# Expert phase: gate/up products computed already transposed from DVE-staged weights, with the routing weight applied at the output copy

A Trainium2 kernel in raw Bass, reviewed for correctness before it was run.

## The reference

~~~python
import numpy as np
import jax
import jax.numpy as jnp
def _softmax(x, axis=-1):
    return jax.nn.softmax(x, axis=axis)
def _gelu(x):
    return jax.nn.gelu(x, approximate=True)
def _silu(x):
    return jax.nn.silu(x)
def _sigmoid(x):
    return jax.nn.sigmoid(x)
def _layernorm(x, axis=-1, eps=1e-05):
    m = jnp.mean(x, axis=axis, keepdims=True)
    v = jnp.var(x, axis=axis, keepdims=True)
    return (x - m) / jnp.sqrt(v + eps)
def _scatter_add(tgt, idx, src, axis=0):
    return tgt.at[idx].add(src)
def _segment_sum(src, seg, n):
    return jax.ops.segment_sum(src, seg, n)
kernel_name = 'mk_seq_postln_d1_jaxref_r4_1978d0'
def setup_inputs(seed: int=0):
    np.random.seed(seed)
    _w = jnp.asarray
    def _L0_attn_setup():
        import jax, jax.numpy as jnp
        import numpy as np
        import math
        B, S, DM, H = (4, 1024, 256, 16)
        HD = DM // H
        key = jax.random.key(seed)
        ks = jax.random.split(key, 5)
        def xavier(k, shape):
            bound = math.sqrt(6.0 / (shape[0] + shape[1]))
            return jax.random.uniform(k, shape, jnp.float32, -bound, bound)
        return {'x': jax.random.normal(ks[0], (B, S, DM), jnp.float32), 'Wq': xavier(ks[1], (DM, DM)), 'Wk': xavier(ks[2], (DM, DM)), 'Wv': xavier(ks[3], (DM, DM)), 'Wfc': xavier(ks[4], (DM, DM))}
    _L0_attn_in = _L0_attn_setup()
    def _L0_ffn_setup():
        import jax, jax.numpy as jnp
        import numpy as np
        from jax import lax
        B, S, H = (2, 256, 256)
        I = 128
        E = 32
        TOP_K = 4
        N_GROUP = 4
        TOPK_GROUP = 2
        SCALE = 2.5
        N_SHARED = 2
        SH_I = I * N_SHARED
        def _route(tokens, router_weight, router_bias):
            logits = tokens.astype(jnp.float32) @ router_weight.astype(jnp.float32).T
            scores = jax.nn.sigmoid(logits)
            sfc = scores + router_bias[None, :]
            T = tokens.shape[0]
            grp = sfc.reshape(T, N_GROUP, E // N_GROUP)
            group_scores = lax.top_k(grp, 2)[0].sum(-1)
            _, gidx = lax.top_k(group_scores, TOPK_GROUP)
            gmask = jax.nn.one_hot(gidx, N_GROUP, dtype=sfc.dtype).sum(1)
            smask = jnp.broadcast_to(gmask[:, :, None], (T, N_GROUP, E // N_GROUP)).reshape(T, E)
            tmp = jnp.where(smask > 0, sfc, 0.0)
            _, topk_idx = lax.top_k(tmp, TOP_K)
            topk_w = jnp.take_along_axis(scores, topk_idx, axis=1)
            topk_w = topk_w / (topk_w.sum(-1, keepdims=True) + 1e-20)
            topk_w = topk_w * SCALE
            return (topk_idx, topk_w)
        key = jax.random.key(seed)
        ks = jax.random.split(key, 10)
        std = 0.02
        return {'hidden_states': jax.random.normal(ks[0], (B, S, H), jnp.float32), 'router_weight': jax.random.normal(ks[1], (E, H), jnp.float32) * std, 'router_bias': jnp.zeros((E,), jnp.float32), 'gate_w': jax.random.normal(ks[2], (E, I, H), jnp.float32) * std, 'up_w': jax.random.normal(ks[3], (E, I, H), jnp.float32) * std, 'down_w': jax.random.normal(ks[4], (E, H, I), jnp.float32) * std, 'shared_gate_w': jax.random.normal(ks[5], (SH_I, H), jnp.float32) * std, 'shared_up_w': jax.random.normal(ks[6], (SH_I, H), jnp.float32) * std, 'shared_down_w': jax.random.normal(ks[7], (H, SH_I), jnp.float32) * std}
    _L0_ffn_in = _L0_ffn_setup()
    _d = {'L0_attn_x': _L0_attn_in['x'], 'L0_attn_Wq': _L0_attn_in['Wq'], 'L0_attn_Wk': _L0_attn_in['Wk'], 'L0_attn_Wv': _L0_attn_in['Wv'], 'L0_attn_Wfc': _L0_attn_in['Wfc'], 'L0_ffn_router_weight': _L0_ffn_in['router_weight'], 'L0_ffn_router_bias': _L0_ffn_in['router_bias'], 'L0_ffn_gate_w': _L0_ffn_in['gate_w'], 'L0_ffn_up_w': _L0_ffn_in['up_w'], 'L0_ffn_down_w': _L0_ffn_in['down_w'], 'L0_ffn_shared_gate_w': _L0_ffn_in['shared_gate_w'], 'L0_ffn_shared_up_w': _L0_ffn_in['shared_up_w'], 'L0_ffn_shared_down_w': _L0_ffn_in['shared_down_w']}
    _x0 = _d['L0_attn_x']
    _d['L0_attn_x'] = jax.random.normal(jax.random.fold_in(jax.random.key(seed), 1), (4, 1024, 256), dtype=_x0.dtype)
    del _x0
    return _d
def reference(L0_attn_x, L0_attn_Wq, L0_attn_Wk, L0_attn_Wv, L0_attn_Wfc, L0_ffn_router_weight, L0_ffn_router_bias, L0_ffn_gate_w, L0_ffn_up_w, L0_ffn_down_w, L0_ffn_shared_gate_w, L0_ffn_shared_up_w, L0_ffn_shared_down_w):
    def _L0_attn_ref(x, Wq, Wk, Wv, Wfc):
        import jax, jax.numpy as jnp
        import numpy as np
        import math
        B, S, DM, H = (4, 1024, 256, 16)
        HD = DM // H
        b, s, dm = x.shape
        h, hd = (H, dm // H)
        Q = (x @ Wq.T).reshape(b, s, h, hd)
        K = (x @ Wk.T).reshape(b, s, h, hd)
        V = (x @ Wv.T).reshape(b, s, h, hd)
        scores = jnp.einsum('bshd,bstd->bsht', Q, K) / math.sqrt(hd)
        attn = jax.nn.softmax(scores, axis=-1)
        out = jnp.einsum('bsht,bstd->bshd', attn, V).reshape(b, s, dm)
        return out @ Wfc.T
    def _L0_ffn_ref(hidden_states, router_weight, router_bias, gate_w, up_w, down_w, shared_gate_w, shared_up_w, shared_down_w):
        import jax, jax.numpy as jnp
        import numpy as np
        from jax import lax
        B, S, H = (2, 256, 256)
        I = 128
        E = 32
        TOP_K = 4
        N_GROUP = 4
        TOPK_GROUP = 2
        SCALE = 2.5
        N_SHARED = 2
        SH_I = I * N_SHARED
        def _route(tokens, router_weight, router_bias):
            logits = tokens.astype(jnp.float32) @ router_weight.astype(jnp.float32).T
            scores = jax.nn.sigmoid(logits)
            sfc = scores + router_bias[None, :]
            T = tokens.shape[0]
            grp = sfc.reshape(T, N_GROUP, E // N_GROUP)
            group_scores = lax.top_k(grp, 2)[0].sum(-1)
            _, gidx = lax.top_k(group_scores, TOPK_GROUP)
            gmask = jax.nn.one_hot(gidx, N_GROUP, dtype=sfc.dtype).sum(1)
            smask = jnp.broadcast_to(gmask[:, :, None], (T, N_GROUP, E // N_GROUP)).reshape(T, E)
            tmp = jnp.where(smask > 0, sfc, 0.0)
            _, topk_idx = lax.top_k(tmp, TOP_K)
            topk_w = jnp.take_along_axis(scores, topk_idx, axis=1)
            topk_w = topk_w / (topk_w.sum(-1, keepdims=True) + 1e-20)
            topk_w = topk_w * SCALE
            return (topk_idx, topk_w)
        tokens = hidden_states.reshape(-1, H)
        topk_idx, topk_w = _route(tokens, router_weight, router_bias)
        gate_vals = jax.nn.silu(jnp.einsum('th,eih->tei', tokens, gate_w))
        up_vals = jnp.einsum('th,eih->tei', tokens, up_w)
        hidden_vals = gate_vals * up_vals
        expert_out = jnp.einsum('tei,ehi->teh', hidden_vals, down_w)
        sel = jnp.take_along_axis(expert_out, topk_idx[:, :, None], axis=1)
        mixed = (sel * topk_w[:, :, None].astype(sel.dtype)).sum(1)
        mixed = mixed.reshape(hidden_states.shape)
        sg = jax.nn.silu(jnp.einsum('bsh,ih->bsi', hidden_states, shared_gate_w))
        su = jnp.einsum('bsh,ih->bsi', hidden_states, shared_up_w)
        shared = jnp.einsum('bsi,hi->bsh', sg * su, shared_down_w)
        return mixed + shared
    x = L0_attn_x
    x = _layernorm(x + _L0_attn_ref(x, L0_attn_Wq, L0_attn_Wk, L0_attn_Wv, L0_attn_Wfc), axis=-1)
    x = _layernorm(x + _L0_ffn_ref(x, L0_ffn_router_weight, L0_ffn_router_bias, L0_ffn_gate_w, L0_ffn_up_w, L0_ffn_down_w, L0_ffn_shared_gate_w, L0_ffn_shared_up_w, L0_ffn_shared_down_w), axis=-1)
    return x
_drawn_inputs = setup_inputs
def setup_inputs(seed=0):
    import zlib
    import numpy as np
    out = dict(_drawn_inputs(seed))
    spreads = {'L0_ffn_router_bias': (0.0, 0.51)}
    factors = {'L0_ffn_router_weight': 4.564,
     'L0_ffn_gate_w': 3.824,
     'L0_ffn_up_w': 3.778,
     'L0_ffn_down_w': 3.778,
     'L0_ffn_shared_gate_w': 3.405,
     'L0_ffn_shared_up_w': 3.363,
     'L0_ffn_shared_down_w': 3.368}
    for name, (base, spread) in spreads.items():
        noise = np.random.default_rng([zlib.crc32(name.encode()), seed]).standard_normal(out[name].shape)
        drawn = base * np.exp(spread * noise) if base else spread * noise
        out[name] = jnp.asarray(drawn.astype(out[name].dtype))
    for name, factor in factors.items():
        out[name] = (out[name] * factor).astype(out[name].dtype)
    return out
~~~

## The kernel before

This version passed the check below.

Parts that the change does not touch are left out, as marked.

~~~python
from contextlib import ExitStack
import concourse.bass as bass
from concourse import mybir
F32 = mybir.dt.float32
BF16 = mybir.dt.bfloat16
U32 = mybir.dt.uint32
I32 = mybir.dt.int32
ALU = mybir.AluOpType
ACT = mybir.ActivationFunctionType
AX = mybir.AxisListType.X
P = 128
NTOK, DM = 4096, 256
NT = NTOK // P
KC = DM // P
NH = 16
HD = DM // NH
NE, EI = 32, 128
TOPK, NGROUP = 4, 4
GSZ = NE // NGROUP
SHI = 256
SCALE = 2.5
EPS = 1e-5
CT = 512
CH = NTOK // CT
TPC = CT // P
SLOT = 8
GRP = CT // SLOT
QB, KB = 2, 4
HALF = 2
SUP = GRP // 4 // HALF
ZWAYS = 4
GB = (2, 0)
ROW = DM + 8
ID, WT = DM, DM + 1
FILL_ACT, FILL_SP = 10, 20
QUAD = 4
MAXTILES = NTOK * TOPK // P + NE - 1
EBITS = 5
assert NE == 1 << EBITS
SLOTS = 2 * P
PADS = SLOTS + SLOTS // QUAD
REGION = NTOK + P
XROWS = NE * REGION + QUAD * P
NOWHERE = 1 << 18
# ... lines 45 to 47 left out
def build(nc, xT, x, wqkv, wfc, wr, rbias, wsgu, wsd, wgu, wd, out):
    xs = nc.dram_tensor("expert_rows", [XROWS, ROW], F32).ap()
    z = nc.dram_tensor("pick_rows", [TOPK * NTOK, DM], F32).ap()
    q_slots = nc.dram_tensor("q_slots", [CH, SLOT, DM, GRP], F32).ap()
    k_slots = nc.dram_tensor("k_slots", [CH, SLOT, DM, GRP], F32).ap()
    v_slots = nc.dram_tensor("v_slots", [CH, SLOT, DM, GRP], F32).ap()
    o_slots = nc.dram_tensor("o_slots", [CH, SLOT, DM, GRP], F32).ap()
    with ExitStack() as ctx:
        def sb(name, shape, dt=F32):
            return ctx.enter_context(nc.sbuf_tensor(name, shape, dt))
        def bank(name):
            return ctx.enter_context(nc.psum_tensor(name, [P, 512], F32))
        def sem(name):
            return ctx.enter_context(nc.semaphore(name))
        def over(tensor, at, *shape):
            size = 1
            for n in shape:
# ... lines 65 to 98 left out
        PT = over(wgu_sb, 14336, HALF, 512)
        O_sb = over(wgu_sb, 15360, HD * GRP)
        xT_sb = [over(wd_sb, i * 1024, KC, CT) for i in range(2)]
        QT = over(wd_sb, 2048, KC, CT)
        KT = over(wd_sb, 3072, KC, CT)
        VT = over(wd_sb, 4096, KC, CT)
        OT = [over(wd_sb, 5120 + i * 1024, KC, CT) for i in range(2)]
        WD_EARLY, GU_EARLY = 5120 // DM, 6144 // (KC * 2 * EI)
# ... lines 107 to 149 left out
        ntile_u = sb("ntile_u", [P, NE], U32)
        ntile = sb("ntile", [P, NE])
        tend = sb("tend", [P, NE])
        ones_e = sb("ones_e", [P, NE])
        past = sb("past", [P, 2, NE])
        pend = sb("pend", [P, 2, NE])
        slot_e = sb("slot_e", [P, 2])
        slot_first = sb("slot_first", [P, 2])
        slot_k = sb("slot_k", [P, 2])
        slot_row = sb("slot_row", [P, 4])
        region0 = sb("region0", [P, NE])
        tab = sb("tab", [1, PADS + NE + 8], I32)
        pack = [sb(f"pack{i}", [1, SLOTS // QUAD]) for i in range(2)]
        packed = sb("packed", [1, SLOTS // QUAD], U32)
        before = sb("before", [1, SLOTS // QUAD], U32)
        quadf = sb("quadf", [P, 1], U32)
        ids = [sb(f"ids{i}", [P, 2], U32) for i in range(2)]
        meta = [sb(f"meta{i}", [P, 2, 2]) for i in range(2)]
        xtT = [over(prod, i * 2 * DM, 2 * KC * P) for i in range(2)]
        chT = over(prod, 4 * DM, 2 * P)
        y_sb = [over(prod, (5 + 2 * i) * DM, 2, DM) for i in range(2)]
        xt = [over(prod, 9 * DM + i * 2 * ROW, 2, ROW) for i in range(2)]
        cth = [over(prod, 9 * DM + 4 * ROW + i * 2 * EI, 2, EI) for i in range(2)]
        cgth = over(prod, 9 * DM + 4 * ROW + 4 * EI, 2, EI)
        ch = over(prod, 9 * DM + 4 * ROW + 6 * EI, 2, EI)
        zt = [over(wgu_sb, i * TPC * TOPK * DM, TPC * TOPK, DM).rearrange("p (t k) c -> p t k c", k=TOPK)
              for i in range(ZWAYS)]
        o2 = [over(wd_sb, i * TPC * DM, TPC, DM) for i in range(2)]
        banks = [bank(f"bank{i}") for i in range(8)]
        tr_ps = banks[3]
        SEMS = """xT_loaded0 xT_loaded1 x_loaded0 x_loaded1 qkv_w small_w big_w consts pads cast zeros bits masks
        q_wr k_wr v_wr o_wr q_rd k_rd v_rd o_rd
        proj_ready evac s_ready smax qk_shift exp_ready p_sum p_rec p_norm pT ptx_ready o_ready o_copied
        y_ready res_ready st mvs veps_ready rstd_ready x1_ready
        x1T_ps x1T_copied logits_ready eneg_ready gu_ready th_ready gth_ready hs_ready sd_ready sx_ready
        route onehot_ready idw_ready staged rank_ready rk pos_ready scat0 scat1 scat2 scat3
        b tabT tab_ready filled_act filled_sp filled_pool
        xt0 xt1 cX_ps cX_copied cmeta ids_ready cgu_ps cth_ready cgth_ready ch_ready chT_ps chT_copied cy_ps cy_copied
        yscat0 yscat1
        d_a d_ps dst_ready dmv_ready dveps_ready drstd_ready dnm_ready o2_ready stored0 stored1""".split()
        S = {name: sem(name) for name in SEMS}
        xT_loaded = [S["xT_loaded0"], S["xT_loaded1"]]
        x_loaded = [S["x_loaded0"], S["x_loaded1"]]
        scattered = [S[f"scat{i}"] for i in range(TPC)]
        xt_loaded = [S["xt0"], S["xt1"]]
        y_scattered = [S["yscat0"], S["yscat1"]]
        z_loaded = [[sem(f"z_loaded{i}_{t}") for t in range(TPC)] for i in range(ZWAYS)]
        stored = [S[f"stored{i}"] for i in range(2)]
        NSMALL = 5 * 16
        NCONST = 13
        NBIG = 5
        QUADS = PADS + NE
        block = ctx.enter_context(nc.Block())
        def wait_apart(eng, semaphore, value):
            goal = value if isinstance(value, int) else eng.snap(eng.to_reg(value))
            eng.wait_ge(S["consts"], NCONST)
            eng.wait_ge(semaphore, goal)
        def n_quads(eng):
            eng.wait_ge(S["tab_ready"], 1)
            return eng.value_load(tab[0:1, QUADS:QUADS + 1], min_val=NTOK * TOPK // P // QUAD - 2,
                                  max_val=(MAXTILES + QUAD - 1) // QUAD - 2) + 2
        def fill_padding(eng, first, last, filled):
            with eng.Fori(first, last) as e:
                row = eng.value_load(tab[0:1, bass.ds(e + PADS, 1)], min_val=0, max_val=XROWS - P)
                eng.dma_start(xs[bass.ds(row, P), :], pad_rows[:, :]).then_inc(filled, 16)
        def slot_rows(dram, n):
            return dram[n].rearrange("t r g -> r t g")
        @block.sync
        def _(sp):
            def load_xT(n):
                if n >= 2:
                    sp.wait_ge(S["proj_ready"], 6 * (n - 1))
                sp.dma_start(xT_sb[n % 2][:, :, :], xT[n * P:(n + 1) * P, :].rearrange("p (k t) -> p k t", k=KC))\
                    .then_inc(xT_loaded[n % 2], 16)
            def load_x(n):
                if n >= 2:
                    sp.wait_ge(S["res_ready"], 2 * (n - 1))
                sp.dma_start(x_sb[n % 2][:, :, :],
                             x[n * CT:(n + 1) * CT, :].rearrange("(k p) c -> p k c", p=P))\
                    .then_inc(x_loaded[n % 2], 16)
# ... lines 230 to 281 left out
            for s in range(CH + 2):
                a, p, q = s, s - 1, s - 2
                if s == CH:
                    sp.wait_ge(S["v_wr"], 64 * CH)
                    sp.wait_ge(S["proj_ready"], 6 * CH)
                    sp.dma_start(wd_sb[:, 0:WD_EARLY * DM], wd[:, 0:WD_EARLY * DM]).then_inc(S["big_w"], 16)
                    sp.wait_ge(S["s_ready"], 2 * CH)
                    width = GU_EARLY * KC * 2 * EI
                    sp.dma_start(wgu_sb[:, 0:width], wgu[:, 0:width]).then_inc(S["big_w"], 16)
                if chunk(q):
                    write_o(q)
# ... lines 293 to 307 left out
            half = (GU_EARLY + 10) * KC * 2 * EI
            sp.dma_start(wgu_sb[:, width:half], wgu[:, width:half]).then_inc(S["big_w"], 16)
            sp.dma_start(wgu_sb[:, half:], wgu[:, half:]).then_inc(S["big_w"], 16)
            sp.wait_ge(S["y_ready"], 2 * CH)
            sp.dma_start(wd_sb[:, WD_EARLY * DM:NE * DM], wd[:, WD_EARLY * DM:NE * DM])\
                .then_inc(S["big_w"], 16)
            quads = n_quads(sp)
            fill_padding(sp, FILL_ACT, FILL_SP, S["filled_sp"])
# ... lines 316 to 319 left out
            sp.wait_ge(S["filled_pool"], 16 * (NE - FILL_SP))
            sp.wait_ge(S["pads"], 16 * QUAD)
            def load_rows(pair, par, first):
                if not first:
                    sp.wait_ge(S["cX_ps"], 2 * pair + par - 1)
                    sp.wait_ge(S["cmeta"], 2 * pair + par - 1)
                for j in range(2):
                    row = sp.value_load(tab[0:1, bass.ds(pair * QUAD + 2 * par + j, 1)],
                                        min_val=0, max_val=XROWS - P)
                    sp.dma_start(xt[par][:, j, :], xs[bass.ds(row, P), :]).then_inc(xt_loaded[par], 16)
            load_rows(0, 0, True)
            load_rows(0, 1, True)
# ... lines 332 to 334 left out
            for par in range(2):
                sp.wait_ge(y_scattered[par], quads * 32)
            for g in range(CH):
                if g >= ZWAYS:
# ... lines 339 to 345 left out
        def _(pool):
            pool.memset(V2, 0.0).then_inc(S["zeros"], 1)
            pool.memset(Q2, 0.0).then_inc(S["zeros"], 1)
            pool.memset(ident[:, :], 1.0).then_inc(S["consts"], 1)
            pool.memset(before_b[:, :], 1.0).then_inc(S["consts"], 1)
            pool.memset(ones_b[:, :], 1.0).then_inc(S["consts"], 1)
# ... lines 352 to 377 left out
            def expand(p, hf):
# ... lines 379 to 381 left out
                for t2 in range(QB):
                    pool.tensor_scalar(PTx[:, hf, :, t2 * NH:(t2 + 1) * NH],
                                       PT[:, hf, :].rearrange("p (i m) -> p i m", m=NH),
                                       t2_mask[:, t2:t2 + 1], None, ALU.mult).then_inc(S["ptx_ready"], 1)
            def scatter_rows(e):
                pool.wait_ge(S["pos_ready"], e + 1)
# ... lines 388 to 405 left out
            def scatter_y(pair, par):
                wait_apart(pool, S["ids_ready"], pair * 2 + par + 1)
                wait_apart(pool, S["cy_copied"], pair * 2 + par + 1)
                for j in range(2):
                    pool.indirect_dma_start(
                        z, bass.IndirectOffsetOnAxis(ap=ids[par][:, j:j + 1], axis=0),
                        y_sb[par][:, j, :], None, bounds_check=TOPK * NTOK - 1,
                        oob_is_err=False).then_inc(y_scattered[par], 16)
            with pool.Fori(0, quads) as quad:
                scatter_y(quad, 0)
                scatter_y(quad, 1)
            for g in range(CH):
# ... lines 418 to 420 left out
                pool.tensor_tensor(drstd[g % 2][:, :], dveps[g % 2][:, :], neg_half[:, :], ALU.pow)\
                    .then_inc(S["drstd_ready"], 1)
        def quads_with_ends(eng, quads, body):
            body(0, 0, False, True)
            body(0, 1, True, True)
# ... lines 426 to 431 left out
        def _(act):
# ... lines 433 to 441 left out
            def stage_rows(e):
                act.wait_ge(S["x1_ready"], TPC * (e + 1))
                act.wait_ge(S["idw_ready"], 2 * e + 2)
                for i in range(TPC):
                    if e:
                        act.wait_ge(scattered[i], 16 * TOPK * e)
                    act.activation(stage[:, i, :, 0:DM],
                                   x1[e % 2][:, i, :].unsqueeze(1).broadcast_to([P, TOPK, DM]), ACT.Copy)
                    act.activation(stage[:, i, :, ID:ID + 2], idw[:, i, :, :], ACT.Copy).then_inc(S["staged"], 1)
            def evacuate(a):
                for j, (dst, landed) in enumerate(((QT, "q_wr"), (QT, "q_wr"), (KT, "k_wr"), (KT, "k_wr"))):
                    act.wait_ge(S["proj_ready"], 6 * a + j + 1)
                    if a and j % 2 == 0:
                        act.wait_ge(S[landed], 32 * a)
                    act.activation(dst[:, j % 2, :], banks[j % 2][:, :], ACT.Copy).then_inc(S["evac"], 1)
                for j in range(2):
                    act.wait_ge(S["proj_ready"], 6 * a + j + 5)
                    if a and j == 0:
                        act.wait_ge(S["v_wr"], 64 * a)
                    act.activation(VT[:, j, :].rearrange("p (s q g) -> p s q g", s=SLOT, q=4),
                                   banks[j][:, :].rearrange("p (q s g) -> p s q g", s=SLOT, q=4),
                                   ACT.Copy).then_inc(S["evac"], 1)
            def copy_o(p):
                for hf in range(HALF):
# ... lines 466 to 469 left out
                    act.activation(to[:, hf, :, :, :],
                                   banks[4 + hf][:, :].rearrange("p (i c d) -> p i c d", c=4, d=HD), ACT.Copy)\
                        .then_inc(S["o_copied"], 1)
            def shared_inputs(b):
                for k in range(KC):
                    act.wait_ge(S["x1T_ps"], KC * b + k + 1)
                    if b:
                        act.wait_ge(S["gu_ready"], 2 * b)
                    act.activation(x1T_sb[:, k, :], banks[2 + k][:, :], ACT.Copy).then_inc(S["x1T_copied"], 1)
                act.wait_ge(S["logits_ready"], b + 1)
                if b:
                    act.wait_ge(S["onehot_ready"], b)
                act.activation(eneg[:, :], banks[6][:, 0:TPC * NE], ACT.Exp, scale=-1.0).then_inc(S["eneg_ready"], 1)
                for f in range(2):
                    act.wait_ge(S["gu_ready"], 2 * b + f + 1)
                    if b:
                        act.wait_ge(S["hs_ready"], 2 * b - 1 + f)
                    act.activation(th[:, f, :], banks[GB[f]][:, :], ACT.Tanh, scale=0.5).then_inc(S["th_ready"], 1)
            for s in range(CH + 4):
                a, p, q, b, e = s, s - 1, s - 2, s - 3, s - 4
# ... lines 490 to 493 left out
                if chunk(q):
                    copy_o(q)
                if chunk(e):
                    stage_rows(e)
                if chunk(a) and s != 1:
                    evacuate(a)
                if chunk(b):
                    shared_inputs(b)
            act.wait_ge(S["tab_ready"], 1)
            fill_padding(act, 0, FILL_ACT, S["filled_act"])
            quads = n_quads(act)
            def copy_xT(n, par):
                act.wait_ge(S["cX_ps"], n + 1)
                if not (isinstance(n, int) and n < 2):
                    act.wait_ge(S["cgu_ps"], n - 1)
                act.activation(xtT[par][:, :], banks[2][:, :], ACT.Copy).then_inc(S["cX_copied"], 1)
            def copy_y(n, par, old):
                act.wait_ge(S["cy_ps"], n + 1)
                if old is not None:
                    act.wait_ge(y_scattered[par], old)
                act.activation(y_sb[par][:, :, :], banks[6 + par][:, :], ACT.Copy)\
                    .then_inc(S["cy_copied"], 1)
            def pairs(quad, par, has_prev, has_next):
                n = quad * 2 + par
                if has_next:
                    copy_xT(n + 1, 1 - par)
                act.wait_ge(S["cgu_ps"], n + 1)
                act.activation(cth[par][:, :, :],
                               banks[par][:, :].rearrange("p (j f) -> p j f", j=2)[:, :, 0:EI],
                               ACT.Tanh, scale=0.5).then_inc(S["cth_ready"], 1)
                if has_prev:
                    first = isinstance(n, int) and n < 3
                    copy_y(n - 1, 1 - par, None if first else (quad * 32 if par else quad * 32 - 32))
            copy_xT(0, 0)
            quads_with_ends(act, quads, pairs)
            copy_y(quads * 2 - 1, 1, quads * 32 - 32)
            for g in range(CH):
                act.wait_ge(S["dnm_ready"], g + 1)
                if g >= 2:
                    act.wait_ge(stored[g % 2], 16 * (g // 2))
                for t in range(TPC):
                    last = act.activation(o2[g % 2][:, t, :],
                                          banks[2 * (g % 4) + t // 2][:, (t % 2) * DM:(t % 2 + 1) * DM],
                                          ACT.Identity, bias=dnm[g % 2][:, t:t + 1], scale=drstd[g % 2][:, t:t + 1])
                last.then_inc(S["o2_ready"], 1)
                act.wait_ge(S["o2_ready"], g + 1)
                act.dma_start(out[g * CT:(g + 1) * CT, :].rearrange("(t p) c -> p t c", p=P), o2[g % 2][:, :, :])\
                    .then_inc(stored[g % 2], 16)
# ... lines 542 to 544 left out
        def _(pe):
            pe.wait_ge(S["qkv_w"], 16)
            def mm(dst, lhsT, rhs, k, n):
                return pe.matmul(dst, lhsT, rhs, start=(k == 0), stop=(k == n - 1))
            def out_project(b):
                pe.wait_ge(S["o_rd"], 32 * (b + 1))
# ... lines 551 to 553 left out
                for i in range(TPC):
                    for k in range(KC):
                        last = mm(banks[i // 2][:, (i % 2) * DM:(i % 2 + 1) * DM],
                                  OT[b % 2][:, k, i * P:(i + 1) * P], wfc_sb[:, k, :], k, KC)
                    if i % 2:
# ... lines 559 to 643 left out
            def gates(b):
# ... lines 645 to 653 left out
                for f in range(2):
                    for u in range(2):
                        at = u * SHI + f * P
                        for k in range(KC):
                            last = mm(banks[GB[f] + u][:, :], wsgu_sb[:, k, at:at + P], x1T_sb[:, k, :], k, KC)
                    last.then_inc(S["gu_ready"], 1)
            for s in range(CH + 4):
# ... lines 661 to 672 left out
                if chunk(e):
                    shared_down(e)
                    count_picks(e)
                if chunk(a) and s != 1:
                    project(a)
                if chunk(b):
                    turn(b)
                    gates(b)
            pe.wait_ge(S["b"], BSTEPS)
            for c in range(4):
                last = pe.transpose(tr_ps[0:1, c * P:(c + 1) * P], slot_row[:, c:c + 1], ident[:, :])
            last.then_inc(S["tabT"], 1)
            pe.wait_ge(S["big_w"], 16 * NBIG)
            quads = n_quads(pe)
            def transposes(n, par, quad):
                pe.wait_ge(xt_loaded[par], quad * 32 + 32)
                if not (isinstance(n, int) and n < 1):
                    pe.wait_ge(S["cX_copied"], n)
                for j in range(2):
                    for k in range(KC):
                        c = (j * KC + k) * P
                        last = pe.transpose(banks[2][:, c:c + P], xt[par][:, j, k * P:(k + 1) * P], ident[:, :])
                last.then_inc(S["cX_ps"], 1)
            def quad_experts(quad):
                return pe.value_load(tab[0:1, bass.ds(quad + SLOTS, 1)], min_val=0, max_val=NE ** (QUAD + 2) - 1)
            def expert(word, slot):
                return (word // NE ** slot) % NE
            def pairs(quad, par, has_prev, has_next):
                n = quad * 2 + par
                if has_next:
                    transposes(n + 1, 1 - par, quad if par == 0 else quad + 1)
                if par == 0:
                    word[0] = quad_experts(quad)
                for j in range(2):
                    woff = expert(word[0], 2 * par + j) * (KC * 2 * EI)
                    if j == 0:
                        pe.wait_ge(S["cX_copied"], n + 1)
                        if not (isinstance(n, int) and n < 2):
                            pe.wait_ge(S["ch_ready"], 2 * n - 2)
                    for k in range(KC):
                        c = (j * KC + k) * P
                        last = mm(banks[par][:, j * 2 * EI:(j + 1) * 2 * EI], xtT[par][:, c:c + P],
                                  wgu_sb[:, bass.ds(woff + k * 2 * EI, 2 * EI)], k, KC)
                    if j == 0 and has_prev:
                        transpose_h(n - 1)
                last.then_inc(S["cgu_ps"], 1)
                if has_prev:
                    down(n - 1, 1 - par, 0 if par else QUAD)
            def transpose_h(n):
                pe.wait_ge(S["ch_ready"], 2 * n + 2)
                if not (isinstance(n, int) and n < 1):
                    pe.wait_ge(S["chT_copied"], n)
                for j in range(2):
                    last = pe.transpose(banks[3][:, j * P:(j + 1) * P], ch[:, j, :], ident[:, :])
                last.then_inc(S["chT_ps"], 1)
            word = [None]
            def down(n, par, slot):
                pe.wait_ge(S["chT_copied"], n + 1)
                if not (isinstance(n, int) and n < 2):
                    pe.wait_ge(S["cy_copied"], n - 1)
                for j in range(2):
                    last = mm(banks[6 + par][:, j * DM:(j + 1) * DM], chT[:, j * P:(j + 1) * P],
                              wd_sb[:, bass.ds(expert(word[0], slot + j) * DM, DM)], 0, 1)
                last.then_inc(S["cy_ps"], 1)
            transposes(0, 0, 0)
            quads_with_ends(pe, quads, pairs)
            transpose_h(quads * 2 - 1)
            down(quads * 2 - 1, 1, 2)
            for g in range(CH):
                if g >= 4:
                    pe.wait_ge(S["o2_ready"], g - 3)
                for t in range(TPC):
                    pe.wait_ge(S["d_a"], TPC * g + t + 1)
                    to = banks[2 * (g % 4) + t // 2][:, (t % 2) * DM:(t % 2 + 1) * DM]
                    at = (g * TPC + t) * DM
                    mm(to, ident[:, :], sx[:, at:at + DM], 0, 3)
                    for k in range(2):
                        last = mm(to, ident[:, :], zt[g % ZWAYS][:, t, k, :], k + 1, 3)
                    last.then_inc(S["d_ps"], 1)
        @block.vector
        def _(dve):
            dve.memset(K2, 0.0).then_inc(S["zeros"], 1)
            dve.memset(stage[:, :, :, WT + 1:ROW], 0.0).then_inc(S["cast"], 1)
            dve.memset(ones_e[:, :], 1.0).then_inc(S["cast"], 1)
            dve.wait_ge(S["bits"], 2)
            dve.tensor_scalar(lower[:, :], lower[:, :], 0.0, None, ALU.is_gt).then_inc(S["masks"], 1)
            dve.tensor_scalar(bit_u[:, :], part_u[:, :], 4, 1, ALU.logical_shift_right, ALU.bitwise_and)\
                .then_inc(S["masks"], 1)
            dve.wait_ge(S["masks"], 2)
            dve.tensor_copy(t2_mask[:, 1:2], bit_u[:, :]).then_inc(S["masks"], 1)
            dve.wait_ge(S["masks"], 3)
            dve.tensor_scalar(t2_mask[:, 0:1], t2_mask[:, 1:2], -1.0, 1.0, ALU.mult, ALU.add).then_inc(S["masks"], 1)
            dve.wait_ge(S["masks"], 4)
            dve.wait_ge(S["consts"], NCONST)
            dve.wait_ge(S["small_w"], NSMALL)
            dve.wait_ge(S["cast"], 2)
            def residual(b):
                dve.wait_ge(x_loaded[b % 2], 16 * (b // 2 + 1))
                for pair in range(2):
                    dve.wait_ge(S["y_ready"], 2 * b + pair + 1)
                    dve.tensor_tensor(res[:, 2 * pair:2 * pair + 2, :], x_sb[b % 2][:, 2 * pair:2 * pair + 2, :],
                                      banks[pair][:, :].rearrange("p (i c) -> p i c", c=DM), ALU.add)\
                        .then_inc(S["res_ready"], 1)
                for i in range(TPC):
# ... lines 777 to 782 left out
                dve.wait_ge(S["mvs"], TPC * (b + 1))
                dve.tensor_scalar(vepst[:, :], mvt[:, :, 1], EPS, None, ALU.add).then_inc(S["veps_ready"], 1)
            def normalise(b):
                dve.wait_ge(S["rstd_ready"], b + 1)
                if b >= 2:
                    dve.wait_ge(S["staged"], TPC * (b - 1))
                for i in range(TPC):
                    dve.tensor_scalar(x1[b % 2][:, i, :], res[:, i, :], mvt[:, i, 0:1], rstdt[:, i:i + 1],
                                      ALU.subtract, ALU.mult).then_inc(S["x1_ready"], 1)
            def score_view(hf):
                return banks[2 + hf][:, :].rearrange("p (i j) -> p i j", j=NH)
# ... lines 794 to 803 left out
            def weights(p, hf):
                dve.wait_ge(S["exp_ready"], 2 * p + hf + 1)
                dve.tensor_reduce(psum_row[:, hf, :], parts(expd, hf), AX, ALU.add).then_inc(S["p_sum"], 1)
                dve.wait_ge(S["p_sum"], 2 * p + hf + 1)
                dve.reciprocal(prec[:, hf, :], psum_row[:, hf, :]).then_inc(S["p_rec"], 1)
# ... lines 809 to 823 left out
            def place(e):
# ... lines 825 to 832 left out
                dve.wait_ge(S["rk"], RK * e + 2)
                dve.tensor_reduce(rank[:, :, :], wsel[:, :, :, :], AX, ALU.add).then_inc(S["rk"], 1)
                dve.wait_ge(S["rk"], RK * e + 3)
                for i in range(TPC):
                    if e:
                        dve.wait_ge(scattered[i], 16 * TOPK * e)
                dve.scalar_tensor_tensor(out=pos[:, :, :], in0=bidx[:, :, 0:TOPK], scalar=float(REGION),
                                         in1=rank[:, :, :], op0=ALU.mult, op1=ALU.add).then_inc(S["pos_ready"], 1)
            def gated(b, f):
                dve.wait_ge(S["th_ready"], 2 * b + f + 1)
                dve.scalar_tensor_tensor(out=th[:, f, :], in0=th[:, f, :], scalar=1.0, in1=banks[GB[f]][:, :],
                                         op0=ALU.add, op1=ALU.mult).then_inc(S["gth_ready"], 1)
                dve.wait_ge(S["gth_ready"], 2 * b + f + 1)
                if b and f == 0:
                    dve.wait_ge(S["sd_ready"], 2 * b)
                dve.scalar_tensor_tensor(out=hsT[:, f, :], in0=th[:, f, :], scalar=0.5, in1=banks[GB[f] + 1][:, :],
                                         op0=ALU.mult, op1=ALU.mult).then_inc(S["hs_ready"], 1)
            def route(b):
                done = [0]
                def at(ins):
                    done[0] += 1
                    return ins.then_inc(S["route"], 1)
                def after():
                    dve.wait_ge(S["route"], b * ROUTE + done[0])
# ... lines 857 to 916 left out
                dve.scalar_tensor_tensor(out=idw[:, :, :, 1], in0=w4[:, :, :], scalar=SCALE / 2,
                                         in1=wrec[:, :].unsqueeze(2).broadcast_to([P, TPC, TOPK]),
                                         op0=ALU.mult, op1=ALU.mult).then_inc(S["idw_ready"], 1)
                dve.tensor_scalar(idw[:, :, :, 0], outid[:, :, :], float(b * CT * TOPK), None, ALU.add)\
                    .then_inc(S["idw_ready"], 1)
# ... lines 922 to 937 left out
            def at(ins):
                steps[0] += 1
                return ins.then_inc(S["b"], 1)
            def after():
                dve.wait_ge(S["b"], steps[0])
# ... lines 943 to 955 left out
            at(dve.tensor_tensor(pend[:, :, :], past[:, :, :],
                                 tend[:, :].unsqueeze(1).broadcast_to([P, 2, NE]), ALU.mult))
            after()
            at(dve.tensor_reduce(slot_first[:, :], pend[:, :, :], AX, ALU.max))
            after()
            at(dve.tensor_tensor(slot_k[:, :], slot_col[:, :], slot_first[:, :], ALU.subtract))
            after()
            at(dve.tensor_scalar(slot_k[:, :], slot_k[:, :], float(P), None, ALU.mult))
            after()
            at(dve.scalar_tensor_tensor(out=slot_row[:, 0:2], in0=slot_e[:, :], scalar=float(REGION),
                                        in1=slot_k[:, :], op0=ALU.mult, op1=ALU.add))
            at(dve.tensor_scalar(slot_row[:, 2:4], slot_e[:, :], float(NE - 1), None, ALU.min))
            assert steps[0] == BSTEPS
            dve.wait_ge(S["tabT"], 1)
            at(dve.tensor_copy(tab[0:1, 0:SLOTS], tr_ps[0:1, 0:SLOTS]))
            experts = tr_ps[0:1, SLOTS:2 * SLOTS].rearrange("p (q j) -> p q j", j=QUAD)
            at(dve.tensor_copy(pack[0][:, :], experts[:, :, QUAD - 1]))
            at(dve.tensor_tensor(tab[0:1, PADS:PADS + NE], region0[0:1, :], ranks_sb[0:1, TPC, :], ALU.add))
            at(dve.tensor_scalar(quadf[:, :], tend[:, NE - 1:NE], float(QUAD - 1 - 2 * QUAD), None, ALU.add))
            after()
            at(dve.tensor_scalar(tab[0:1, QUADS:QUADS + 1].bitcast(U32), quadf[0:1, :], 2, None,
                                 ALU.logical_shift_right))
            for j in (2, 1, 0):
                after()
                to = packed[:, :] if j == 0 else pack[(j + 1) % 2][:, :]
                at(dve.scalar_tensor_tensor(out=to, in0=pack[j % 2][:, :], scalar=float(NE),
                                            in1=experts[:, :, j], op0=ALU.mult, op1=ALU.add))
            after()
            tab_u = tab[0:1, :].bitcast(U32)
            at(dve.tensor_scalar(before[:, 1:], packed[:, 0:SLOTS // QUAD - 1], 2 * EBITS, QUAD * EBITS,
                                 ALU.logical_shift_right, ALU.logical_shift_left))
            at(dve.tensor_copy(tab_u[:, SLOTS:SLOTS + 1], packed[:, 0:1]))
            after()
            at(dve.tensor_tensor(tab_u[:, SLOTS + 1:PADS], before[:, 1:], packed[:, 1:], ALU.bitwise_or))
            after()
            dve.memset(quadf[:, :], 0.0).then_inc(S["tab_ready"], 1)
            quads = n_quads(dve)
            def copy_meta(n, par, quad):
                dve.wait_ge(xt_loaded[par], quad * 32 + 32)
                if not (isinstance(n, int) and n < 2):
                    dve.wait_ge(S["ids_ready"], n - 1)
                dve.tensor_copy(meta[par][:, :, :], xt[par][:, :, ID:ID + 2]).then_inc(S["cmeta"], 1)
            def pairs(quad, par, has_prev, has_next):
                n = quad * 2 + par
                if has_next:
                    copy_meta(n + 1, 1 - par, quad + par)
                g_u = banks[par][:, :].rearrange("p (j f) -> p j f", j=2)
                dve.wait_ge(S["cth_ready"], n + 1)
                dve.scalar_tensor_tensor(out=cgth[:, :, :], in0=cth[par][:, :, :], scalar=1.0,
                                         in1=g_u[:, :, 0:EI], op0=ALU.add, op1=ALU.mult)\
                    .then_inc(S["cgth_ready"], 1)
                dve.wait_ge(S["cgth_ready"], n + 1)
                dve.wait_ge(S["cmeta"], n + 1)
                if has_prev:
                    dve.wait_ge(S["chT_ps"], n)
                for j in range(2):
                    dve.scalar_tensor_tensor(out=ch[:, j, :], in0=cgth[:, j, :], scalar=meta[par][:, j, 1:2],
                                             in1=g_u[:, j, EI:2 * EI], op0=ALU.mult, op1=ALU.mult)\
                        .then_inc(S["ch_ready"], 1)
                dve.wait_ge(S["chT_ps"], n + 1)
                if has_prev:
                    dve.wait_ge(S["cy_ps"], n)
                dve.tensor_copy(chT[:, :], banks[3][:, 0:2 * P]).then_inc(S["chT_copied"], 1)
                if not (isinstance(n, int) and n < 2):
                    dve.wait_ge(y_scattered[par], quad * 32)
                dve.tensor_copy(ids[par][:, :], meta[par][:, :, 0]).then_inc(S["ids_ready"], 1)
            copy_meta(0, 0, 0)
            quads_with_ends(dve, quads, pairs)
            def add_picks(g):
                for t in range(TPC):
                    dve.wait_ge(z_loaded[g % ZWAYS][t], 16 * (g // ZWAYS + 1))
                    dve.tensor_tensor(zt[g % ZWAYS][:, t, 0:2, :], zt[g % ZWAYS][:, t, 0:2, :],
                                      zt[g % ZWAYS][:, t, 2:4, :], ALU.add).then_inc(S["d_a"], 1)
            def scale_mean(g):
                dve.wait_ge(S["drstd_ready"], g + 1)
                if g >= 2:
                    dve.wait_ge(S["o2_ready"], g - 1)
                dve.scalar_tensor_tensor(out=dnm[g % 2][:, :], in0=dmv[g % 2][:, :, 0], scalar=-1.0,
                                         in1=drstd[g % 2][:, :], op0=ALU.mult, op1=ALU.mult)\
                    .then_inc(S["dnm_ready"], 1)
            def moments(g):
                for t in range(TPC):
                    dve.wait_ge(S["d_ps"], TPC * g + 2 * (t // 2) + 2)
                    dve.bn_stats(dstats[g % 2][:, t, :],
                                 banks[2 * (g % 4) + t // 2][:, (t % 2) * DM:(t % 2 + 1) * DM])\
                        .then_inc(S["dst_ready"], 1)
                for t in range(TPC):
                    dve.wait_ge(S["dst_ready"], TPC * g + t + 1)
                    dve.bn_aggr(dmv[g % 2][:, t, :], dstats[g % 2][:, t, :]).then_inc(S["dmv_ready"], 1)
                dve.wait_ge(S["dmv_ready"], TPC * (g + 1))
                dve.tensor_scalar(dveps[g % 2][:, :], dmv[g % 2][:, :, 1], EPS, None, ALU.add)\
                    .then_inc(S["dveps_ready"], 1)
            for g in range(CH + 2):
# ... lines 1049 to 1054 left out
ROUTE = 39
RK = 3
BSTEPS = 13
def kernel(L0_attn_x, L0_attn_Wq, L0_attn_Wk, L0_attn_Wv, L0_attn_Wfc, L0_ffn_router_weight,
# ... lines 1059 to 1087 left out
    for name, a in ins.items():
        a = np.ascontiguousarray(a)
        arrays[f"in_{name}"] = a
        args.append(nc.dram_tensor(f"in_{name}", a.shape, mybir.dt.from_np(a.dtype), kind="ExternalInput").ap())
    args.append(nc.dram_tensor("out_0", (NTOK, DM), F32, kind="ExternalOutput").ap())
# ... lines 1093 to 1096 left out
~~~

## The change

The change removes the PE transpose of the hidden activations from the expert loop. The vector engine copies each tile's gate/up weights to a fixed buffer `ws`, so they can be the stationary operand and the product comes out as [expert feature, token], ready to be the stationary operand of the down projection. Tokens no longer lie on partitions at the gating step, so the routing weight moves to the PSUM-to-SBUF copy of the expert output, as a per-partition scale. A second metadata buffer `kept` holds ids and weights until that later copy and scatter.

~~~diff
--- before.py
+++ after.py
@@ -164,15 +164,15 @@
         before = sb("before", [1, SLOTS // QUAD], U32)
         quadf = sb("quadf", [P, 1], U32)
         ids = [sb(f"ids{i}", [P, 2], U32) for i in range(2)]
         meta = [sb(f"meta{i}", [P, 2, 2]) for i in range(2)]
+        kept = [sb(f"kept{i}", [P, 2, 2]) for i in range(2)]
         xtT = [over(prod, i * 2 * DM, 2 * KC * P) for i in range(2)]
-        chT = over(prod, 4 * DM, 2 * P)
-        y_sb = [over(prod, (5 + 2 * i) * DM, 2, DM) for i in range(2)]
-        xt = [over(prod, 9 * DM + i * 2 * ROW, 2, ROW) for i in range(2)]
-        cth = [over(prod, 9 * DM + 4 * ROW + i * 2 * EI, 2, EI) for i in range(2)]
-        cgth = over(prod, 9 * DM + 4 * ROW + 4 * EI, 2, EI)
-        ch = over(prod, 9 * DM + 4 * ROW + 6 * EI, 2, EI)
+        y_sb = [over(prod, (4 + 2 * i) * DM, 2, DM) for i in range(2)]
+        xt = [over(prod, 8 * DM + i * 2 * ROW, 2, ROW) for i in range(2)]
+        cth = [over(prod, 8 * DM + 4 * ROW + i * 2 * P, 2 * P) for i in range(2)]
+        hT = [over(prod, 8 * DM + 4 * ROW + (4 + 2 * i) * P, 2 * P) for i in range(2)]
+        ws = [over(prod, 8 * DM + 4 * ROW + 8 * P + i * 2 * KC * 2 * EI, 2, KC * 2 * EI) for i in range(2)]
         zt = [over(wgu_sb, i * TPC * TOPK * DM, TPC * TOPK, DM).rearrange("p (t k) c -> p t k c", k=TOPK)
               for i in range(ZWAYS)]
         o2 = [over(wd_sb, i * TPC * DM, TPC, DM) for i in range(2)]
         banks = [bank(f"bank{i}") for i in range(8)]
@@ -183,9 +183,9 @@
         y_ready res_ready st mvs veps_ready rstd_ready x1_ready
         x1T_ps x1T_copied logits_ready eneg_ready gu_ready th_ready gth_ready hs_ready sd_ready sx_ready
         route onehot_ready idw_ready staged rank_ready rk pos_ready scat0 scat1 scat2 scat3
         b tabT tab_ready filled_act filled_sp filled_pool
-        xt0 xt1 cX_ps cX_copied cmeta ids_ready cgu_ps cth_ready cgth_ready ch_ready chT_ps chT_copied cy_ps cy_copied
+        xt0 xt1 cX_ps cX_copied cmeta kept ws_ready ids_ready cgu_ps cth_ready cgth_ready ch_ready cy_ps cy_copied
         yscat0 yscat1
         d_a d_ps dst_ready dmv_ready dveps_ready drstd_ready dnm_ready o2_ready stored0 stored1""".split()
         S = {name: sem(name) for name in SEMS}
         xT_loaded = [S["xT_loaded0"], S["xT_loaded1"]]
@@ -207,8 +207,12 @@
         def n_quads(eng):
             eng.wait_ge(S["tab_ready"], 1)
             return eng.value_load(tab[0:1, QUADS:QUADS + 1], min_val=NTOK * TOPK // P // QUAD - 2,
                                   max_val=(MAXTILES + QUAD - 1) // QUAD - 2) + 2
+        def quad_experts(eng, quad):
+            return eng.value_load(tab[0:1, bass.ds(quad + SLOTS, 1)], min_val=0, max_val=NE ** (QUAD + 2) - 1)
+        def expert(word, slot):
+            return (word // NE ** slot) % NE
         def fill_padding(eng, first, last, filled):
             with eng.Fori(first, last) as e:
                 row = eng.value_load(tab[0:1, bass.ds(e + PADS, 1)], min_val=0, max_val=XROWS - P)
                 eng.dma_start(xs[bass.ds(row, P), :], pad_rows[:, :]).then_inc(filled, 16)
@@ -508,20 +512,22 @@
                     act.wait_ge(S["cgu_ps"], n - 1)
                 act.activation(xtT[par][:, :], banks[2][:, :], ACT.Copy).then_inc(S["cX_copied"], 1)
             def copy_y(n, par, old):
                 act.wait_ge(S["cy_ps"], n + 1)
+                act.wait_ge(S["kept"], n + 1)
                 if old is not None:
                     act.wait_ge(y_scattered[par], old)
-                act.activation(y_sb[par][:, :, :], banks[6 + par][:, :], ACT.Copy)\
-                    .then_inc(S["cy_copied"], 1)
+                for j in range(2):
+                    last = act.activation(y_sb[par][:, j, :], banks[6 + par][:, j * DM:(j + 1) * DM], ACT.Copy,
+                                          scale=kept[par][:, j, 1:2])
+                last.then_inc(S["cy_copied"], 1)
             def pairs(quad, par, has_prev, has_next):
                 n = quad * 2 + par
                 if has_next:
                     copy_xT(n + 1, 1 - par)
                 act.wait_ge(S["cgu_ps"], n + 1)
-                act.activation(cth[par][:, :, :],
-                               banks[par][:, :].rearrange("p (j f) -> p j f", j=2)[:, :, 0:EI],
-                               ACT.Tanh, scale=0.5).then_inc(S["cth_ready"], 1)
+                act.activation(cth[par][:, :], banks[par][:, 0:2 * P], ACT.Tanh, scale=0.5)\
+                    .then_inc(S["cth_ready"], 1)
                 if has_prev:
                     first = isinstance(n, int) and n < 3
                     copy_y(n - 1, 1 - par, None if first else (quad * 32 if par else quad * 32 - 32))
             copy_xT(0, 0)
@@ -692,52 +698,39 @@
                     for k in range(KC):
                         c = (j * KC + k) * P
                         last = pe.transpose(banks[2][:, c:c + P], xt[par][:, j, k * P:(k + 1) * P], ident[:, :])
                 last.then_inc(S["cX_ps"], 1)
-            def quad_experts(quad):
-                return pe.value_load(tab[0:1, bass.ds(quad + SLOTS, 1)], min_val=0, max_val=NE ** (QUAD + 2) - 1)
-            def expert(word, slot):
-                return (word // NE ** slot) % NE
+            word = [None]
             def pairs(quad, par, has_prev, has_next):
                 n = quad * 2 + par
                 if has_next:
                     transposes(n + 1, 1 - par, quad if par == 0 else quad + 1)
                 if par == 0:
-                    word[0] = quad_experts(quad)
+                    word[0] = quad_experts(pe, quad)
+                pe.wait_ge(S["cX_copied"], n + 1)
+                pe.wait_ge(S["ws_ready"], n + 1)
+                if not (isinstance(n, int) and n < 2):
+                    pe.wait_ge(S["ch_ready"], n - 1)
                 for j in range(2):
-                    woff = expert(word[0], 2 * par + j) * (KC * 2 * EI)
-                    if j == 0:
-                        pe.wait_ge(S["cX_copied"], n + 1)
-                        if not (isinstance(n, int) and n < 2):
-                            pe.wait_ge(S["ch_ready"], 2 * n - 2)
-                    for k in range(KC):
-                        c = (j * KC + k) * P
-                        last = mm(banks[par][:, j * 2 * EI:(j + 1) * 2 * EI], xtT[par][:, c:c + P],
-                                  wgu_sb[:, bass.ds(woff + k * 2 * EI, 2 * EI)], k, KC)
-                    if j == 0 and has_prev:
-                        transpose_h(n - 1)
+                    for u in range(2):
+                        for k in range(KC):
+                            c = (j * KC + k) * P
+                            w = (2 * k + u) * EI
+                            last = mm(banks[par][:, (2 * u + j) * P:(2 * u + j + 1) * P],
+                                      ws[par][:, j, w:w + EI], xtT[par][:, c:c + P], k, KC)
                 last.then_inc(S["cgu_ps"], 1)
                 if has_prev:
                     down(n - 1, 1 - par, 0 if par else QUAD)
-            def transpose_h(n):
-                pe.wait_ge(S["ch_ready"], 2 * n + 2)
-                if not (isinstance(n, int) and n < 1):
-                    pe.wait_ge(S["chT_copied"], n)
-                for j in range(2):
-                    last = pe.transpose(banks[3][:, j * P:(j + 1) * P], ch[:, j, :], ident[:, :])
-                last.then_inc(S["chT_ps"], 1)
-            word = [None]
             def down(n, par, slot):
-                pe.wait_ge(S["chT_copied"], n + 1)
+                pe.wait_ge(S["ch_ready"], n + 1)
                 if not (isinstance(n, int) and n < 2):
                     pe.wait_ge(S["cy_copied"], n - 1)
                 for j in range(2):
-                    last = mm(banks[6 + par][:, j * DM:(j + 1) * DM], chT[:, j * P:(j + 1) * P],
+                    last = mm(banks[6 + par][:, j * DM:(j + 1) * DM], hT[par][:, j * P:(j + 1) * P],
                               wd_sb[:, bass.ds(expert(word[0], slot + j) * DM, DM)], 0, 1)
                 last.then_inc(S["cy_ps"], 1)
             transposes(0, 0, 0)
             quads_with_ends(pe, quads, pairs)
-            transpose_h(quads * 2 - 1)
             down(quads * 2 - 1, 1, 2)
             for g in range(CH):
                 if g >= 4:
                     pe.wait_ge(S["o2_ready"], g - 3)
@@ -992,36 +985,55 @@
             quads = n_quads(dve)
             def copy_meta(n, par, quad):
                 dve.wait_ge(xt_loaded[par], quad * 32 + 32)
                 if not (isinstance(n, int) and n < 2):
+                    dve.wait_ge(S["kept"], n - 1)
+                dve.tensor_copy(meta[par][:, :, :], xt[par][:, :, ID:ID + 2]).then_inc(S["cmeta"], 1)
+            def copy_weights(n, par, quad, slot):
+                word = quad_experts(dve, quad)
+                if not (isinstance(n, int) and n < 2):
+                    dve.wait_ge(S["cgu_ps"], n - 1)
+                for j in range(2):
+                    last = dve.tensor_copy(ws[par][:, j, :],
+                                           wgu_sb[:, bass.ds(expert(word, slot + j) * (KC * 2 * EI), KC * 2 * EI)])
+                last.then_inc(S["ws_ready"], 1)
+            def label_rows(n, par, old):
+                if old is not None:
+                    dve.wait_ge(y_scattered[par], old)
+                dve.tensor_copy(ids[par][:, :], kept[par][:, :, 0]).then_inc(S["ids_ready"], 1)
+            def keep_meta(n, par):
+                dve.wait_ge(S["cmeta"], n + 1)
+                if not (isinstance(n, int) and n < 2):
                     dve.wait_ge(S["ids_ready"], n - 1)
-                dve.tensor_copy(meta[par][:, :, :], xt[par][:, :, ID:ID + 2]).then_inc(S["cmeta"], 1)
+                    dve.wait_ge(S["cy_copied"], n - 1)
+                dve.tensor_copy(kept[par][:, :, :], meta[par][:, :, :]).then_inc(S["kept"], 1)
             def pairs(quad, par, has_prev, has_next):
                 n = quad * 2 + par
+                if has_prev:
+                    keep_meta(n - 1, 1 - par)
                 if has_next:
                     copy_meta(n + 1, 1 - par, quad + par)
-                g_u = banks[par][:, :].rearrange("p (j f) -> p j f", j=2)
+                    copy_weights(n + 1, 1 - par, quad + par, 0 if par else 2)
                 dve.wait_ge(S["cth_ready"], n + 1)
-                dve.scalar_tensor_tensor(out=cgth[:, :, :], in0=cth[par][:, :, :], scalar=1.0,
-                                         in1=g_u[:, :, 0:EI], op0=ALU.add, op1=ALU.mult)\
+                dve.scalar_tensor_tensor(out=cth[par][:, :], in0=cth[par][:, :], scalar=1.0,
+                                         in1=banks[par][:, 0:2 * P], op0=ALU.add, op1=ALU.mult)\
                     .then_inc(S["cgth_ready"], 1)
                 dve.wait_ge(S["cgth_ready"], n + 1)
-                dve.wait_ge(S["cmeta"], n + 1)
+                if not (isinstance(n, int) and n < 2):
+                    dve.wait_ge(S["cy_ps"], n - 1)
+                dve.tensor_tensor(hT[par][:, :], cth[par][:, :], banks[par][:, 2 * P:4 * P], ALU.mult)\
+                    .then_inc(S["ch_ready"], 1)
                 if has_prev:
-                    dve.wait_ge(S["chT_ps"], n)
-                for j in range(2):
-                    dve.scalar_tensor_tensor(out=ch[:, j, :], in0=cgth[:, j, :], scalar=meta[par][:, j, 1:2],
-                                             in1=g_u[:, j, EI:2 * EI], op0=ALU.mult, op1=ALU.mult)\
-                        .then_inc(S["ch_ready"], 1)
-                dve.wait_ge(S["chT_ps"], n + 1)
-                if has_prev:
-                    dve.wait_ge(S["cy_ps"], n)
-                dve.tensor_copy(chT[:, :], banks[3][:, 0:2 * P]).then_inc(S["chT_copied"], 1)
-                if not (isinstance(n, int) and n < 2):
-                    dve.wait_ge(y_scattered[par], quad * 32)
-                dve.tensor_copy(ids[par][:, :], meta[par][:, :, 0]).then_inc(S["ids_ready"], 1)
+                    dve.wait_ge(S["kept"], n)
+                    first = isinstance(n, int) and n < 3
+                    label_rows(n - 1, 1 - par, None if first else (quad * 32 if par else quad * 32 - 32))
             copy_meta(0, 0, 0)
+            dve.wait_ge(S["big_w"], 16 * NBIG)
+            copy_weights(0, 0, 0, 0)
             quads_with_ends(dve, quads, pairs)
+            keep_meta(quads * 2 - 1, 1)
+            dve.wait_ge(S["kept"], quads * 2)
+            label_rows(quads * 2 - 1, 1, quads * 32 - 32)
             def add_picks(g):
                 for t in range(TPC):
                     dve.wait_ge(z_loaded[g % ZWAYS][t], 16 * (g // ZWAYS + 1))
                     dve.tensor_tensor(zt[g % ZWAYS][:, t, 0:2, :], zt[g % ZWAYS][:, t, 0:2, :],
~~~

## The check

The check is the build for the chip, then a run in the instruction-level simulator with its race detector on. The run must end, and the outputs must be finite and agree with the reference within bounds. The ways it can end:

A. it passes
B. a data race: two accesses to the same memory (SBUF, PSUM or DRAM) that nothing orders, a PSUM bank conflict among them
C. a semaphore race: a wait that different increments can meet, or an increment or clear that is not ordered with a wait and can change what the wait sees
D. deadlock or hang: instructions wait on each other for ever, whether the build finds the cycle, the simulator stops, or the run times out
E. NaN or inf turns up in an output or on the way
F. wrong values: finite, but they differ from the reference by more than the check allows
G. a read of memory that was never written or still holds another tile's data, or an access out of bounds
H. the build refuses the kernel: no space, an operand or instruction that the hardware rules do not allow, or a check of the builder such as low-precision accumulation
I. the chip stops the program with an error

## The review, before the run

Pair n has parity par. SP, PE, ACT and DVE run n = 0 and 1 with Python integers, then with register values.

**ws.** DVE writes it in `copy_weights(n+1)` during its trip n; PE reads it.
- RAW: `pe.wait_ge(S["ws_ready"], n + 1)`. The increment sits on the second of two in-order copies, as ACT already does for `o2_ready`.
- WAR: the call for pair m waits for `cgu_ps >= m-1`, so the matmuls of m-2 are done.
- The source `wgu_sb` is covered by `dve.wait_ge(S["big_w"], 16 * NBIG)`; five loads give 80.
- The later `zt` loads into `wgu_sb` follow all `y_scattered`, hence `cy_copied`, `cy_ps`, `cgu_ps` and `ws_ready`. The new DVE reads are therefore ordered before them.

**Slots.** From par 0 the next tile uses word `quad`, slots 2 and 3. From par 1 it uses word `quad+1`, slots 0 and 1. The last trip has no next. The largest offset is 31·512+512 = 16384, the end of `wgu_sb`.

**Banks 0 and 1.** PE refills bank par after `ch_ready >= n-1`, which now counts one per pair. That follows DVE's last read for n-2 and, through `cth_ready`, ACT's tanh. Each k-group finishes before the next starts in the bank, so a later start flag harms no open sum. Banks 2, 6 and 7 keep their old handshakes; both halves of `copy_y` precede `cy_copied`.

**cth.** It is updated in place. ACT's tanh for n+2 waits for `cgu_ps >= n+3`, which PE reaches only after `ch_ready >= n+1`. The two DVE steps are separated by `cgth_ready`.

**hT.** DVE waits for `cy_ps >= n-1` before overwriting the copy that down(n-2) read. PE's down waits for `ch_ready >= n+1`.

**meta and kept.**
- `keep_meta(m)` waits for `cmeta >= m+1`, and from m = 2 for `ids_ready` and `cy_copied >= m-1`. Both earlier readers of `kept[par]` are then finished.
- `copy_meta(m)` waits for `kept >= m-1`, so `meta` is not overwritten early.
- ACT waits for `kept >= n+1` before reading the scale.

**ids.** In trip n, `label_rows(n-1)` waits for `quad*32` when par is 1 and `quad*32-32` when par is 0. That is every earlier scatter of that parity. No further scatter on that semaphore can start before this label, so the count is unambiguous. The tail adds the final keep and label, giving `2*quads` of each, as Pool and ACT expect.

**Deadlock.** In DVE trip n, `cgu_ps >= n` needs `ws_ready >= n` from trip n-2. `cy_copied >= n-2` needs ACT trip n-2, which needs `kept >= n-2`, also from DVE trip n-2. `cth_ready >= n+1` needs `ws_ready >= n+1` from trip n-1, and ACT's preceding `copy_y(n-2)` needs `kept >= n-1`, also from trip n-1. `cy_ps >= n-1` needs `ch_ready` from trip n-2. Every edge points backwards.

**Layout.** `w = (2*k+u)*EI` matches gate then up inside each k block. Output column block `2*u+j` puts gates in 0:2P and ups in 2P:4P. `hT` is [EI, token], the right lhsT. The scale is per token, the partition of y, and the down projection is linear in it. SCALE/2 stays in the stored weight. The DVE product has only one PSUM input.

**Least trust.** In the expert loop `prod` is now used up to 8·256 + 4·264 + 8·128 + 2·1024 = 6176 words, where its views there used to end at 4384. Its declaration is not shown, so a size refusal cannot be excluded. Earlier tenants of that range should be finished, since DVE writes `ws` only after `tab_ready`, `xt_loaded` and `big_w`. More register arithmetic on DVE and `ACT.Copy` with a tensor scale are lesser build risks.

A 0.81, B 0.04, C 0.01, D 0.02, E 0.01, F 0.02, G 0.02, H 0.06, I 0.01

Forecast: A

## The result

The version passed the check. It also gave the right result on a Trainium2 chip.

## Which parts matter

Each of these was run through the same check:

- the change without its part at lines 512 to 523 (from `if old is not None:`) of the kernel before: was refused by the build ("IndexError: too many indices for AP: access pattern is 2-dimensional, but 3 were indexed /   line 435, in build: @block.scalar /   line 532, in _: quads_with_ends(act, quads, pairs)")

## Why

The run shows that the whole change passes and gives the right result on a chip. The orderings below are read from the code. Except for the one cut at the end, leaving a line out is not run.

**Staged weights.** DVE writes `ws[par]` and PE reads it as the stationary operand. PE waits with `pe.wait_ge(S["ws_ready"], n + 1)`. Before overwriting, `copy_weights` for pair m waits for `cgu_ps` at m-1, which means pair m-2 has finished its matmuls. By itself a bound one lower would cover only pair m-3. As the code stands the count is also implied: in trip m-2 DVE already waited for `cth_ready` at m-1, and ACT's tanh for that pair had waited for `cgu_ps` at m-1. The wait `dve.wait_ge(S["big_w"], 16 * NBIG)` is also new: before the change only PE read the expert part of `wgu_sb` in this loop, so only PE needed it.

**Two metadata lifetimes.** The routing weight is now used by ACT at `scale=kept[par][:, j, 1:2]`, after the down projection. By then `meta[par]` may be due for the next tile. `kept` bridges the gap. `keep_meta` for pair m waits for `cmeta` at m+1. From m = 2 it also waits for `ids_ready` and `cy_copied` at m-1, so both readers of the old contents are done. ACT waits for `kept` at n+1. DVE waits on its own `kept` before `label_rows`. The Trainium skill's page "VectorE: DVE Perf Modes" says program order does not make a same-engine read-after-write safe between two consecutive DVE instructions, which is the case in the tail; inside a trip other DVE instructions lie between.

**Scatter counts.** Each pair's scatter adds 32 to its parity's semaphore. In a trip with par 1, `label_rows` handles pair 2·quad, which has `quad` earlier scatters of its parity, so it waits for `quad*32`. With par 0 it handles pair 2·quad-1, with quad-1 earlier ones, so `quad*32-32`. The tail uses `quads*32-32`. A bound 32 too high at these places would wait for the scatter that needs this very label.

**In-place gating and bank reuse.** `cth[par]` is written by tanh, then by DVE in place, then read for `hT`. `cgth_ready` separates the two DVE steps. `ch_ready` now rises once per pair instead of twice, and PE's waits changed with it, from `2 * n - 2` to `n - 1` and from `2 * n + 2` to `n + 1`. Keeping the old numbers would soon have asked for counts that need matmuls PE has not yet issued: `2 * n - 2` from n = 3 on, `2 * n + 2` from n = 1 on.

**No cycle.** In DVE trip n, the wait in `copy_weights(n+1)` needs pair n-1's matmuls, whose weights were staged in trip n-2. `label_rows(n-1)` needs the scatter of pair n-3, whose label comes from DVE trip n-2 and whose copy from ACT trip n-2. Both lie earlier.

**Numerics.** The down projection is linear in the routing weight, so a scale per token on its output replaces a scale per token on its input, up to rounding. Tokens lie on the partitions of the output, where a `[P, 1]` scale works.

**The part left out.** Restoring the old ACT code from `if old is not None:` was refused with "IndexError: too many indices for AP: access pattern is 2-dimensional, but 3 were indexed". `cth` had become two-dimensional while the old tanh indexed it as `cth[par][:, :, :]`. `body(0, 0, False, True)` reaches that line first. This shows that the declaration and its use must change together. It does not show what an unscaled `copy_y` would produce: by reading, the routing weight would vanish from the expert output and the values would be wrong (not run). No run tests any of the waits singly.

## On a chip

The chip run agreed here, which the simulator pass alone did not promise. The Trainium skill's page "PSUM — Partial Sum Buffer" says that two engines on one bank and quadrant at the same time raise a hardware error, and that colliding reads return wrong data; the waits in the code keep PE, ACT and DVE apart on banks 0, 1, 6 and 7. Nothing shown measures whether the change made the kernel faster.

## The review in hindsight

The forecast was right. What decided it was following each reused buffer to its last reader by count: `cgu_ps` at m-1 for `ws`, `ids_ready` together with `cy_copied` for `kept`, and 32 per scatter for `ids`.

The deadlock paragraph claimed that "Every edge points backwards" without listing every edge. It omitted DVE's wait on `y_scattered` in `label_rows`, which runs through Pool, and SP's waits on `cX_ps` and `cmeta` before a row load. The `label_rows` edge goes back to DVE and ACT trip n-2. SP's `cmeta` wait for pair m is met by `copy_meta` of pair m-2, which DVE issues before its trip m-2. The conclusion stands, but those edges deserved a line.

The place named for least trust, the growth of the expert loop's use of `prod` to 6176 words, rested on a declaration in lines left out, and the build accepted it. Doubt there was reasonable at the price given.

## What to carry to other kernels

When a per-row factor moves to a later stage of a pipeline, find out how long its buffer must now live, and check that every new reader is waited for before the buffer is filled again. When a semaphore changes from two increments per trip to one, recompute every wait on it. When a buffer changes shape, change every index into it in the same edit: the cut that kept the old three-index use was refused by the build.
